# A change to a kernel

A Trainium2 kernel in raw Bass. Each change is traced through the code before it is run; then its result is given, and at the end why.

## The inputs

From the reference program:

~~~python
kernel_name = 'mk_vit_tower_d1_tok_img2048_r4_af148f'
~~~

The reference program's inputs, by name, type and shape:

~~~text
x: float32 [8, 256, 64, 2]
L0_tok_log_dt: float32 [256]
L0_tok_log_w_real: float32 [256, 64]
L0_tok_w_imag: float32 [256, 64]
L0_attn_w_q: float32 [512, 2048]
L0_attn_w_k: float32 [512, 512]
L0_attn_w_v: float32 [512, 512]
L0_attn_w_o: float32 [2048, 512]
L0_ffn_select_weight: float32 [8, 512, 8]
L0_ffn_select_mean_diff: float32 [8, 512]
L0_ffn_imp_center: float32 [8]
L0_ffn_imp_slope: float32 [8]
L0_ffn_lora_update: float32 [8, 512, 8]
L0_ffn_lora_degen: float32 [8, 512, 8]
L0_ffn_bias_w: float32 [8, 512]
L0_ffn_debias_w: float32 [8, 512]
~~~

## The kernel

This version passes the check below. Parts that the changes do not touch are left out, as marked.

~~~python
from contextlib import ExitStack
import numpy as np
import concourse.bass as bass
from concourse import mybir
F32 = mybir.dt.float32
F32R = mybir.dt.float32r
I32 = mybir.dt.int32
ALU = mybir.AluOpType
ACT = mybir.ActivationFunctionType
AX = mybir.AxisListType
P = 128
NB = 8
S = 256
D = 512
NS = 64
NH, NKV, HD = 16, 4, 128
NG = NKV
QH = NH // NKV
KC = D // P
TT = S // P
WC = HD + 2 * HD + QH * HD
# ... lines 22 to 26 left out
NQ = 16
QH8 = P // NQ
# ... lines 29 to 53 left out
NCK = KC + QH
# ... lines 55 to 69 left out
def steps(engine, body, unrolled=()):
# ... lines 71 to 77 left out
def w_width(g):
    return WC if g % 2 == 0 else WC - HD
def key_bank(g, b):
    return 7 if g % 2 == 0 or (isinstance(b, int) and b == 0) else 0
# ... lines 82 to 93 left out
def tower(nc, mix_c, mix_s, log_dt, log_wr, w_im, w_qkv, w_o, w_gate, w_gmul, w_upd, centers, slopes, consts, out):
    v_dram = nc.dram_tensor("later_v", [NB, P, S], F32, kind="Internal").ap()
    x_dram = nc.dram_tensor("mixed", [S, NB, D], F32, kind="Internal").ap()
    top = ExitStack()
    with top:
        def sem(name):
            return top.enter_context(nc.semaphore(name))
# ... lines 101 to 103 left out
        banks = [quad[:, k, :] for k in range(4)]
# ... lines 105 to 114 left out
        wk = sb("w_hi", [P, KC, WC], F32R)
        wl = sb("w_lo", [P, KC, WC], F32R)
# ... lines 117 to 202 left out
        xt_h = sb("xt_hi", [P, NB, KC, S], F32R)
        xt_l = sb("xt_lo", [P, NB, KC, S], F32R)
# ... lines 205 to 233 left out
        def raw_slot(n):
            if n < NCK:
                return n % 2 + (4 if 2 <= n < KC else 0)
            return (n - NCK) % 4
        def raw_chunk(n):
            width = w_width(n // NCK) if n % NCK < KC else D
            k = raw_slot(n)
            if k >= 4:
# ... lines 242 to 251 stand in the diff
            return n + 1 - sum(dve_splits(m) for m in range(n + 1))
        def raw_parts(n):
            return 2 if n % NCK < KC and n // NCK % 2 == 0 else 1
        def raw_turn(n):
            return sum(raw_parts(m) for m in range(n + 1) if raw_slot(m) == raw_slot(n))
        cst_in, par_in, mix_in, gate_in = sem("cst_in"), sem("par_in"), sem("mix_in"), sem("gate_in")
        raw_in = [sem(f"raw_in{k}") for k in range(6)]
        w_hi, w_lo, w_lo_dve = sem("w_hi_done"), sem("w_lo_done"), sem("w_lo_dve_done")
        chain, nrm_parts, nrm_sum = sem("dve_chain"), sem("nrm_parts"), sem("nrm_sum")
        mag_ready, ang_ready, trig_ready = sem("mag_ready"), sem("angles_ready"), sem("trig_ready")
        abs_done, v_done, u_done, rot_done = sem("abs_done"), sem("v_table"), sem("u_table"), sem("rotated_v")
        level_two, wim_in, d_poles, pa_pool, pool_prod, p_mag, p_prod, pa_done, pb_done = (
            sem("level_two"), sem("wim_in"), sem("d_of_poles"), sem("pa_of_pool"), sem("pool_products"), sem("p_times_mag"), sem("p_products"), sem("pa_ready"), sem("pb_ready"))
        left_ready, t2_done = sem("left_ready"), sem("t2_done")
# ... lines 266 to 272 stand in the diff
            sem("early_var"), sem("early_pool"), sem("early_rstd"), sem("early_xn"), sem("early_xt"), sem("early_hi"),
            sem("early_lo"), sem("x_early"))
        pw_done, cw_mm, cw_done = sem("pw_done"), sem("cw_mm"), sem("cw_done")
        ln_st, ln_var, ln_pool, ln_rstd, xn_ready = (
            sem("ln_stats"), sem("ln_var"), sem("ln_pool"), sem("ln_rstd"), sem("xn_ready"))
        xt_ready, xt_hi, xt_lo = sem("xt_ready"), sem("xt_hi_done"), sem("xt_lo_done")
        proj, swapped, kq_cos, rot_sin, kq_rot, kq_hi, kq_lo = (
            sem("proj_ready"), sem("swapped"), sem("kq_cos"), sem("rot_sin"), sem("kq_rotated"), sem("kq_hi_done"),
            sem("kq_lo_done"))
        s_ready, s_masked, p_exp, r_ready, p_norm = (
            sem("scores_ready"), sem("scores_masked"), sem("p_exp"), sem("rinv_ready"), sem("p_norm"))
        tr_ready, pt_hi, pt_lo = sem("tr_ready"), sem("pt_hi_done"), sem("pt_lo_done")
        v_ready, v_hi, v_lo = sem("v_ready"), sem("v_hi_done"), sem("v_lo_done")
        v_next_done, v_stored, v_loaded, ffn_in = sem("v_next_done"), sem("v_stored"), sem("v_loaded"), sem("ffn_in")
        pv_ready, ot_hi, ot_lo = sem("pv_ready"), sem("ot_hi_done"), sem("ot_lo_done")
        o_ready, x_added = sem("o_ready"), sem("x_added")
        f_ready, f_read, gate, e_ready, m_ready = (
            sem("f_ready"), sem("f_read"), sem("gate_chain"), sem("gate_exp"), sem("m_ready"))
        xn_scaled, xn_added, x7_added = sem("xn_scaled"), sem("xn_added"), sem("last_xn_added")
        mt_ready, mt_done, d_ready, out_ready, stored = (
            sem("mt_ready"), sem("mt_done"), sem("d_ready"), sem("out_ready"), sem("stored"))
        block = top.enter_context(nc.Block())
        def half_rows(hh):
            return slice(hh * NS, (hh + 1) * NS)
        def tokens_of(hh, t):
            first = hh * P + t * NS
            return slice(first, first + NS)
        def store_half(engine, bb, t, hh):
            engine.dma_start(out[bb, tokens_of(hh, t), :], x[half_rows(hh), t, bb, :]).then_inc(stored, 16)
        def columns_of(tile, t):
            return tile.rearrange("p (hh t c) -> p t hh c", hh=2, t=TT)[:, t]
        def columns_of_pair(tile, q, t):
            return tile[:, 0, 2 * q:2 * q + 2, :].rearrange("p k (hh t c) -> p k t hh c", hh=2, t=TT)[:, :, t]
        def pair_of(bank):
            return banks[bank][:, 0:S].rearrange("p (k hh c) -> p k hh c", k=2, hh=2)
        def by_rows(tile, j):
            return tile[:].rearrange("p t h (hh c) -> p (h hh) t c", hh=2)[:, 4 * j:4 * j + 4]
# ... lines 310 to 315 left out
        def wait_apart(engine, signal, value, slot):
            engine.wait_ge(signal, value)
            if signal in (ln_var, early_var, r_ready, gate):
                nc.gpsimd.tensor_tensor(spare[:, slot:slot + 1], cst[0:1, 0:1], cst[0:1, 0:1], ALU.add)
            else:
                nc.vector.tensor_copy(spare[:, slot:slot + 1], cst[0:1, 0:1])
        @block.sync
        def _(sp):
            sp.dma_start(lg[:, 0, :], log_dt.rearrange("(hh h) -> hh h", hh=2).unsqueeze(1).to_broadcast(
                [2, NS, P])).then_inc(par_in, 16)
            sp.dma_start(wim[:], w_im).then_inc(wim_in, 16)
            sp.dma_start(cst[:], consts).then_inc(cst_in, 16)
            def load_raw(n):
                g, k = divmod(n, NCK)
                before = [m for m in range(n) if raw_slot(m) == raw_slot(n)]
                if before:
                    wait_split(sp, before[-1])
                elif n >= NCK:
                    sp.wait_ge(xt_ready, 2 * NB)
                if k < KC:
                    sp.dma_start(raw_chunk(n)[:, 0:WC - HD], w_qkv[g, k]).then_inc(raw_in[raw_slot(n)], 16)
                    if g % 2 == 0:
                        sp.dma_start(raw_chunk(n)[:, WC - HD:WC], w_qkv[g + 1, k, :, HD:2 * HD]).then_inc(
                            raw_in[raw_slot(n)], 16)
                else:
                    sp.dma_start(raw_chunk(n), w_o[g, k - KC]).then_inc(raw_in[raw_slot(n)], 16)
            for n in range(KC):
                load_raw(n)
            for hh in range(2):
                rows, cols = slice(hh * NS, (hh + 1) * NS), slice(hh * P, (hh + 1) * P)
                sp.dma_start(cre[rows].rearrange("p q e -> p (q e)"),
                             mix_c[0:NS, cols, :].rearrange("p h c -> p (h c)")).then_inc(mix_in, 16)
                for r in range(2):
                    sp.dma_start(cim[rows, :, r, :],
                                 mix_s[0:NS, cols, :].rearrange("p (q h) c -> p q (h c)", q=NQ)).then_inc(mix_in, 16)
            sp.dma_start(fw_mix[:], w_gate).then_inc(gate_in, 16)
            sp.dma_start(dbs[:], w_gmul).then_inc(gate_in, 16)
            sp.dma_start(ctr[:], centers.unsqueeze(0).to_broadcast([P, NE])).then_inc(gate_in, 16)
            sp.dma_start(slp[:], slopes.unsqueeze(0).to_broadcast([P, NE])).then_inc(gate_in, 16)
            rows = x_dram.rearrange("(hh q m t) c (a j) -> q hh (t c a) m j", hh=2, q=NQ, t=2, j=64)
            def store_mixed(q, s, evacuated):
# ... lines 357 to 362 stand in the diff
            with sp.Fori(0, NQ // 4) as it:
                for s in range(2):
                    store_mixed(it * 2 + s, s, it * 2 + (s + 1))
# ... lines 366 to 383 stand in the diff
            def store_v(g, b):
                sp.wait_ge(v_next_done, (g // 2) * NB + b + 1)
                sp.dma_start(v_dram[b], later).then_inc(v_stored, 16)
            def load_v(g, b):
                sp.wait_ge(v_stored, 16 * (g // 2 + 1) * NB)
                if b:
                    sp.wait_ge(v_lo, g * NB + b)
                sp.dma_start(later, v_dram[b]).then_inc(v_loaded, 16)
            def load_ffn():
                wait_split(sp, NCK * NG - QH)
                sp.dma_start(fw[:], w_gate).then_inc(ffn_in, 16)
                wait_split(sp, NCK * NG - QH + 1)
                sp.dma_start(dw[:], w_upd).then_inc(ffn_in, 16)
# ... lines 397 to 406 left out
            load_raws(KC + 2, NCK)
            store_v(0, 1)
            load_raws(NCK, NCK + 2)
            store_vs(0, 2, NB - 2)
            load_raws(NCK + 2, NCK + KC)
            store_vs(0, NB - 2, NB)
            load_v(1, 0)
            load_raws(NCK + KC, 2 * NCK)
            load_vs(1, 1, 3)
            load_raws(2 * NCK, 2 * NCK + KC)
            load_vs(1, 3, NB)
            load_raws(2 * NCK + KC, 3 * NCK)
            store_vs(2, 0, 2)
            load_raws(3 * NCK, 3 * NCK + KC)
            store_vs(2, 2, NB)
            load_v(3, 0)
            load_raws(3 * NCK + KC, 4 * NCK)
# ... lines 424 to 426 left out
            def store_tile(bb, t, counted, halves=range(2)):
                sp.wait_ge(out_ready, counted)
                for hh in halves:
                    store_half(sp, bb, t, hh)
            with sp.Fori(0, NB - 3) as bb:
# ... lines 432 to 435 left out
            for k, bb in enumerate((NB - 1, NB - 2)):
                for t in range(TT):
                    store_tile(bb, t, 2 * (NB - 2 + k) + t + 1, (0,))
            sp.wait_ge(stored, 16 * 2 * NB * TT)
        @block.gpsimd
        def _(pool):
            def split_lo(n):
                k = n % NCK
                pool.wait_ge(w_hi, n + 1)
                if k < KC:
                    hi, lo = wk[:, k, 0:w_width(n // NCK)], wl[:, k, 0:w_width(n // NCK)]
                else:
                    hi, lo = woh[:, k - KC, :], wol[:, k - KC, :]
                nc.gpsimd.tensor_tensor(lo, raw_chunk(n), hi.bitcast(F32), ALU.subtract).then_inc(w_lo, 1)
            def chunk(q, s):
                grid = lambda t: t.rearrange("p r h (c a) -> p (r h) c a", c=NB)
                nc.gpsimd.tensor_tensor(
                    grid(g2[s][:]),
                    cim[:, q].rearrange("p r (h c) -> p (r h) c", c=NB).unsqueeze(3).to_broadcast([P, 2 * QH8, NB, LE]),
                    pb[:, q].rearrange("p r (h a) -> p (r h) a", a=LE).unsqueeze(2).to_broadcast([P, 2 * QH8, NB, LE]),
                    ALU.mult)
                nc.gpsimd.tensor_tensor(
                    grid(g1[s][:, 1:2]),
                    cre[:, q].rearrange("p (h c) -> p h c", c=NB).unsqueeze(3).to_broadcast([P, QH8, NB, LE]),
                    pa[:, q, 1].rearrange("p (h a) -> p h a", a=LE).unsqueeze(2).to_broadcast([P, QH8, NB, LE]),
# ... lines 461 to 480 left out
            nc.gpsimd.tensor_tensor(flat_level(ang[:, 2]), flat_level(ang[:, 0]), flat_level(rnd[:, 2]),
                                    ALU.subtract).then_inc(ang_ready, 1)
# ... lines 483 to 485 left out
            for k in range(2):
                qs = slice(k * HALF_Q, (k + 1) * HALF_Q)
                m = mag[:, 2].rearrange("p (q h) e -> p q (h e)", q=NQ)[:, qs].unsqueeze(2).to_broadcast(
                    [P, HALF_Q, 2, 64])
                nc.gpsimd.tensor_tensor(ptab[:, qs], ptab[:, qs], m, ALU.mult).then_inc(p_mag, 1)
            def per_pole(t):
                return t[:, HALF_Q * QH8:].rearrange("p (q h) -> p q h", q=HALF_Q).unsqueeze(3).to_broadcast(
                    [P, HALF_Q, QH8, LE])
            second = slice(HALF_Q, NQ)
            grid = lambda t: t.rearrange("p q (h e) -> p q h e", h=QH8)
# ... lines 496 to 504 left out
            for hh in range(2):
                if hh:
                    pool.wait_ge(pb_done, 2)
                with pool.Fori(hh * NQ // 4 or 1, (hh + 1) * NQ // 4) as it:
                    for s in range(2):
                        pool.wait_ge(mixed, it * 2 + (s - 1))
                        chunk(it * 2 + s, s)
            pool.wait_ge(pw_done, KC)
            def early_norm():
                mv, rstd = norm_set(0)["mv"], norm_set(0)["rstd"]
                wait_apart(pool, early_var, 1, 8)
# ... lines 516 to 525 stand in the diff
                nc.gpsimd.tensor_tensor(rstd[:, 1:2], mv[:, 1, 1:2], cst[:, C_EPS:C_EPS + 1], ALU.add).then_inc(ln_pool, 1)
                pool.wait_ge(ln_pool, 1)
                nc.gpsimd.tensor_tensor(rstd[:, 1:2], rstd[:, 1:2], cst[:, C_POW:C_POW + 1], ALU.pow).then_inc(ln_rstd, 1)
            def norm(m):
                rstd = norm_set(m)["rstd"]
                pool.wait_ge(ln_var, m + 1)
                nc.gpsimd.tensor_tensor(rstd, norm_set(m)["mv"][:, :, 1], cst[:, C_EPS:C_EPS + TT], ALU.add).then_inc(ln_pool, 1)
                pool.wait_ge(ln_pool, m + 1)
                nc.gpsimd.tensor_tensor(rstd, rstd, cst[:, C_POW:C_POW + TT], ALU.pow).then_inc(ln_rstd, 1)
            def rotate_sin(s, j):
                view, table, _, _ = rope_view(j)
                pool.wait_ge(swapped, s * 3 + (j + 1))
                nc.gpsimd.tensor_tensor(view(sw), view(sw), table(sinT), ALU.mult).then_inc(rot_sin, 1)
            def kq_rest(s, j):
                _, _, part, flat = rope_view(j)
                pool.wait_ge(kq_hi, s * 3 + (j + 1))
                nc.gpsimd.tensor_tensor(flat(kl), part(kq), flat(kh).bitcast(F32), ALU.subtract).then_inc(kq_lo, 1)
            def rotate(s):
                for j in range(3):
                    rotate_sin(s, j)
# ... lines 546 to 553 stand in the diff
            norm(2)
            rotate_sin(0, 2)
            def add_normed(bb):
                mem = norm_set(NB + bb)
                normed = mem["xn"]
                wait_apart(pool, gate, bb * GATE + GATE, 8)
# ... lines 560 to 565 left out
            def normalise_probs(i):
                for j in range(QH):
                    if j % 2 == 0:
                        wait_apart(pool, r_ready, i * 2 + (j // 2 + 1), 6 + j // 2)
                    for t, cols in ((0, slice(0, P)), (1, slice(P, 3 * P))):
                        last = nc.gpsimd.tensor_scalar(sm[:, j, cols], sm[:, j, cols], rinv[:, 2 * j + t:2 * j + t + 1],
                                                       1.0, ALU.mult, ALU.mult)
                    last.then_inc(p_norm, 1)
            def step(g, b, at):
# ... lines 575 to 583 left out
                if g < NG - 1 and at == NB - 2:
                    for k in range(KC):
                        if not dve_splits((g + 1) * NCK + k):
                            split_lo((g + 1) * NCK + k)
                if at == 0:
                    for k in range(KC, NCK):
                        split_lo(g * NCK + k)
            rotate_sin(1, 0)
            for n in (KC, KC + 1):
                split_lo(n)
# ... lines 594 to 600 left out
            for k in range(KC + 2, NCK):
                split_lo(k)
# ... lines 603 to 625 left out
        def _(act):
            def split_hi(n):
                k = n % NCK
                act.wait_ge(raw_in[raw_slot(n)], 16 * raw_turn(n))
                dst = wk[:, k, 0:w_width(n // NCK)] if k < KC else woh[:, k - KC, :]
                nc.scalar.activation(dst, raw_chunk(n), ACT.Copy).then_inc(w_hi, 1)
# ... lines 632 to 679 left out
            def evacuate(n, s):
                for hh in range(2):
                    last = nc.scalar.activation(st[s][:, hh, :, :].rearrange("p m j -> p (m j)"),
                                                banks[2 * s + hh][:, 0:4 * 64], ACT.Copy)
# ... lines 684 to 698 left out
            for lo, hi in ((1, TURN_AT), (TURN_AT, NQ // 2 - 1)):
                if lo == TURN_AT:
                    turn_p(1)
                with act.Fori(lo, hi) as it:
                    for s in range(2):
# ... lines 704 to 708 left out
                        act.wait_ge(xd_out[s], it * 32)
                        evacuate(it * 2 + s, s)
            for s in range(2):
                act.wait_ge(mixed, NQ - 1 + s)
                act.wait_ge(xd_out[s], (NQ // 2 - 1) * 32)
                evacuate(NQ - 2 + s, s)
            act.wait_ge(cw_mm, 1)
            nc.scalar.activation(cw[:], banks[7][:, 0:FC], ACT.Copy).then_inc(cw_done, 1)
            nc.scalar.activation(rinv[:, 0:1], cst[:, 0:1], ACT.Exp)
            def xt_half(q, t, bank):
                return nc.scalar.activation(columns_of_pair(xt_h, q, t), pair_of(bank), ACT.Copy)
            for q in range(2):
                act.wait_ge(early_xt, q + 1)
                xt_half(q, 0, 5 + q).then_inc(early_hi, 1)
            def xt1(b):
                for q in range(2):
                    act.wait_ge(xt_ready, b * 2 + (q + 1))
                    nc.scalar.activation(xt_h[:, b, 2 * q:2 * q + 2, :].rearrange("p k s -> p (k s)"),
                                         banks[5 + q][:], ACT.Copy).then_inc(xt_hi, 1)
            def xt2(bb, first_bank=5):
                for q in range(2):
                    act.wait_ge(xt_ready, bb * 2 + (2 * NB + q + 1))
                    nc.scalar.activation(xnt[:, 2 * q:2 * q + 2, :].rearrange("p k s -> p (k s)"),
                                         banks[first_bank + q][:], ACT.Copy).then_inc(xt_hi, 1)
            def swap(s, parts=range(3), keys=7):
                for j in parts:
                    view, _, _, _ = rope_view(j)
                    act.wait_ge(proj, s * 3 + (j + 1))
# ... lines 737 to 741 left out
            def round_kq(s, parts=range(3)):
                for j in parts:
                    _, _, part, flat = rope_view(j)
# ... lines 745 to 755 left out
            def keep_next_v(g, b):
                if g % 2 == 0:
                    act.wait_ge(v_ready, b + ((g // 2) * NB + 1))
                    if g or not isinstance(b, int) or b:
                        act.wait_ge(v_stored, b * 16 + 16 * (g // 2) * NB)
                    if g and isinstance(b, int) and b == 0:
                        act.wait_ge(v_lo, g * NB)
# ... lines 763 to 769 stand in the diff
            split_hi(KC)
            swap(0, (2,))
            round_kq(0, (1,))
            split_hi(KC + 1)
            round_kq(0, (2,))
            round_v(0, 0)
# ... lines 776 to 784 left out
            def exponents(i):
                for j in range(QH):
                    act.wait_ge(s_masked, i * 4 + (j + 1))
                    for t, cols in ((0, slice(0, P)), (1, slice(P, 3 * P))):
                        n = 2 * j + t
                        last = nc.scalar.activation(sm[:, j, cols], sm[:, j, cols], ACT.Exp, scale=-1.0,
# ... lines 791 to 800 left out
            def step(g, b, at):
# ... lines 802 to 804 left out
                swap(i + 1, (0,), key_bank(*after))
# ... lines 806 to 815 left out
                if g < NG - 1 and at == NB - 2:
                    act.wait_ge(proj, (8 * (g + 1)) * 3)
                    for k in range(KC):
                        split_hi((g + 1) * NCK + k)
                if at == 0:
                    act.wait_ge(o_ready, 8 * g * 2)
                    for k in range(KC, NCK):
                        split_hi(g * NCK + k)
# ... lines 824 to 839 left out
            for k in range(KC + 2, NCK):
# ... lines 841 to 858 left out
            for t in range(TT):
                act.wait_ge(xt_ready, 2 * (2 * NB - 1) + t + 1)
                nc.scalar.activation(xnt[:, :, t * P:(t + 1) * P], banks[3 + t][:].rearrange("p (k s) -> p k s", k=KC),
                                     ACT.Copy).then_inc(xt_hi, 1)
# ... lines 863 to 873 left out
        def _(dve):
# ... lines 875 to 905 left out
            def reduce_angles(k, src):
                step = ROUND / LE ** k
                link(v.tensor_scalar(flat(rnd[:, k]), flat(src), step, step, ALU.add, ALU.subtract))
                v.tensor_tensor(flat(ang[:, k]), flat(src), flat(rnd[:, k]), ALU.subtract).then_inc(ang_ready, 1)
# ... lines 910 to 956 left out
            v.tensor_copy(d_first, dd[:, :, 0:HALF_Q * QH8]).then_inc(d_poles, 1)
# ... lines 958 to 1002 left out
            for lo, hi in ((1, TURN_AT), (TURN_AT, NQ // 2)):
# ... lines 1004 to 1026 left out
            def norm_stat(src, t):
                v.bn_stats(stats[:, t, :], src(t)).then_inc(ln_st, 1)
            def norm_collect(m):
                wait_apart(dve, ln_st, m * 2 + 2, 4)
                for t in range(TT):
                    last = v.bn_aggr(norm_set(m)["mv"][:, t, :], stats[:, t, :])
                last.then_inc(ln_var, 1)
            def norm_stats(src, m):
                for t in range(TT):
                    norm_stat(src, t)
                norm_collect(m)
            def norm_apply(src, m, second=False):
                mem = norm_set(m)
                dve.wait_ge(ln_rstd, m + 1)
                if second and isinstance(m, int) and m == NB:
                    wait_split(dve, NCK * NG - 1)
                elif second and mem is norm_sets[0]:
                    dve.wait_ge(xn_added, m * 2 - 2 * NB)
                if not isinstance(m, int) or m:
                    dve.wait_ge(xt_ready, m * 2)
                for t in range(TT):
                    last = v.tensor_scalar(mem["xn"][:, t, :], src(t), mem["mv"][:, t, 0:1], mem["rstd"][:, t:t + 1],
                                           ALU.subtract, ALU.mult)
                last.then_inc(xn_ready, 1)
            def tokens(b):
                return lambda t: x[:, t, b, :]
            def xt_rest(b):
                for q in range(2):
                    dve.wait_ge(xt_hi, b * 2 + (q + 1))
                    v.tensor_tensor(xt_l[:, b, 2 * q:2 * q + 2, :].rearrange("p k s -> p (k s)"), banks[5 + q][:],
                                    xt_h[:, b, 2 * q:2 * q + 2, :].rearrange("p k s -> p (k s)").bitcast(F32),
                                    ALU.subtract).then_inc(xt_lo, 1)
            def rope(s, j, keys=7):
                view, table, _, _ = rope_view(j)
# ... lines 1061 to 1063 left out
            def rope_add(s, j):
                view, _, _, _ = rope_view(j)
# ... lines 1066 to 1068 left out
            def v_rest(g, s):
                dve.wait_ge(v_hi, s + 1)
                v.tensor_tensor(vl[:], v_of(0) if g % 2 == 0 else v_next[:], vh[:].bitcast(F32),
                                ALU.subtract).then_inc(v_lo, 1)
            def half_apply(t):
                mem = norm_set(0)
                return v.tensor_scalar(mem["xn"][:, t, :], x[:, t, 0, :], mem["mv"][:, t, 0:1], mem["rstd"][:, t:t + 1],
                                       ALU.subtract, ALU.mult)
# ... lines 1077 to 1102 stand in the diff
                dve.wait_ge(kq_hi, s * 3 + (j + 1))
                v.tensor_tensor(flat(kl), part(kq), flat(kh).bitcast(F32), ALU.subtract).then_inc(kq_lo, 1)
            rope(0, 0)
            dve.wait_ge(x_third, 64)
            norm_stats(tokens(2), 2)
            rope(0, 1)
# ... lines 1109 to 1120 left out
            def gate_read(bb, bank=0):
                dve.wait_ge(cw_done, 1)
                dve.wait_ge(f_ready, bb + 1)
                read_gates(norm_set(NB + bb), banks[bank][:].rearrange("p (t c) -> p t c", t=TT), TT)
            def read_gates(mem, f, tiles):
                v.tensor_tensor(mem["gu"], f[:, :, 0:64], cw[:, 0:64].unsqueeze(1).to_broadcast([P, tiles, 64]), ALU.subtract)
                v.scalar_tensor_tensor(mem["score"], f[:, :, 64:72], -2.0,
                                       cw[:, 64:72].unsqueeze(1).to_broadcast([P, tiles, NE]), ALU.mult, ALU.add)
                v.tensor_tensor(mem["gm"], f[:, :, 72:FC], cw[:, 72:FC].unsqueeze(1).to_broadcast([P, tiles, 64]),
                                ALU.subtract).then_inc(f_read, 1)
# ... lines 1131 to 1138 left out
            def gate_scores(bb, mem=None, tiles=TT):
# ... lines 1140 to 1150 left out
                then(v.tensor_tensor(z, z, ctr[:].unsqueeze(1).to_broadcast([P, tiles, NE]), ALU.subtract))
# ... lines 1152 to 1160 left out
            def last_scores(bb, mem, f, tiles):
# ... lines 1162 to 1164 left out
                v.tensor_tensor(gu, f[:, :, 0:64], cw[:, 0:64].unsqueeze(1).to_broadcast([P, tiles, 64]), ALU.subtract)
# ... lines 1166 to 1174 left out
                then(v.tensor_tensor(z, z, ctr[:].unsqueeze(1).to_broadcast([P, tiles, NE]), ALU.subtract))
                then(v.tensor_tensor(z, z, slp[:].unsqueeze(1).to_broadcast([P, tiles, NE]), ALU.mult))
                assert n[0] == GATE_Z
                v.tensor_tensor(mem["gm"], f[:, :, 72:FC], cw[:, 72:FC].unsqueeze(1).to_broadcast([P, tiles, 64]),
                                ALU.subtract)
# ... lines 1180 to 1214 left out
            def attn_rest(i, j, first_bank=1):
                dve.wait_ge(ot_hi, i * 2 + (j + 1))
                v.tensor_tensor(by_rows(otl, j), natural(banks[first_bank + j]), by_rows(oth, j).bitcast(F32),
                                ALU.subtract).then_inc(ot_lo, 1)
            def masked_scores(i, first=False, v_group=None):
                for j in range(QH):
                    wait_apart(dve, s_ready, i * 4 + (j + 1), j)
                    for t, cols, m in ((0, slice(0, P), mask[:, P:2 * P]), (1, slice(P, 3 * P), mask)):
                        n = 2 * j + t
                        last = v.tensor_tensor_reduce(out=sm[:, j, cols], in0=banks[3 + j][:, cols], in1=m,
# ... lines 1225 to 1235 left out
            def probs_rest(i):
                for j in range(3):
                    dve.wait_ge(pt_hi, i * 3 + (j + 1))
                    v.tensor_tensor(ptl[:, j, :], banks[5 + j][:], pth[:, j, :].bitcast(F32),
                                    ALU.subtract).then_inc(pt_lo, 1)
            def step(g, b, at):
                i = b + 8 * g
                masked_scores(i, v_group=g)
                if needs_norm1(g, at):
                    norm_stats(tokens(b + 3), b + 3)
                if needs_ffn(g, at):
                    norm_apply(tokens(b - 2), b + (NB - 2), second=True)
                reciprocals(i)
                rope(i + 1, 0, key_bank(*step_after(g, b, at)))
# ... lines 1250 to 1259 left out
                rope(i + 1, 2)
                rope_add(i + 1, 2)
                probs_rest(i)
                if needs_norm1(g, at):
                    norm_apply(tokens(b + 3), b + 3)
                if needs_ffn(g, at):
# ... lines 1266 to 1276 stand in the diff
                    norm_stats(tokens(b - 1), b + (NB - 1))
                attn_rest(i, 0)
            masked_scores(0, True)
            reciprocals(0, (0,))
            v_rest(0, 0)
            norm_apply(tokens(2), 2)
# ... lines 1283 to 1291 left out
            dve.wait_ge(x_rest, 16 * 4 * 5)
            norm_stats(tokens(3), 3)
            norm_apply(tokens(3), 3)
# ... lines 1295 to 1299 left out
            norm_apply(tokens(NB - 3), 2 * NB - 3, second=True)
# ... lines 1301 to 1304 left out
            norm_stat(tokens(NB - 2), 0)
# ... lines 1306 to 1308 left out
            norm_stat(tokens(NB - 2), 1)
            norm_collect(2 * NB - 2)
            gate_read(NB - 3, 2)
            attn_rest(last, 0, 0)
            norm_apply(tokens(NB - 2), 2 * NB - 2, second=True)
# ... lines 1314 to 1316 left out
            def last_stats(t):
                dve.wait_ge(x_added, 2 * last + t + 1)
                norm_stat(tokens(NB - 1), t)
                wait_apart(dve, ln_st, 2 * (2 * NB - 1) + t + 1, 4)
                v.bn_aggr(norm_set(2 * NB - 1)["mv"][:, t, :], stats[:, t, :]).then_inc(tile_var, 1)
            def last_apply(t):
                mem = norm_set(2 * NB - 1)
                dve.wait_ge(tile_rstd, t + 1)
                v.tensor_scalar(mem["xn"][:, t, :], x[:, t, NB - 1, :], mem["mv"][:, t, 0:1], mem["rstd"][:, t:t + 1],
                                ALU.subtract, ALU.mult).then_inc(tile_xn, 1)
# ... lines 1327 to 1348 left out
        def _(pe):
            mmul = nc.tensor.matmul
            def split_product(dst, parts, start=True, stop=True):
                n = len(parts)
                for k, (lh, ll, rh, rl) in enumerate(parts):
                    mmul(dst, lh, rh, start=start and k == 0, stop=False, skip_group_check=True)
                    mmul(dst, ll, rh, start=False, stop=False, skip_group_check=True)
                    last = mmul(dst, lh, rl, start=False, stop=stop and k == n - 1, skip_group_check=True)
                return last
            def chunk(s):
                for m in range(QH8 // 2):
                    for k, (g, r) in enumerate(((g1, 0), (g1, 1), (g2, 0), (g2, 1))):
                        for t in range(2):
                            for hh in range(2):
                                rows = slice(hh * NS, (hh + 1) * NS)
                                last = mmul(banks[2 * s + hh][t * 64:(t + 1) * 64, m * 64:(m + 1) * 64],
                                            g[s][rows, r, 2 * m + t, :], bt[s][rows, r, 2 * m + t, :],
                                            start=m == 0 and k == 0, stop=m == QH8 // 2 - 1 and k == 3,
                                            skip_group_check=True)
                last.then_inc(mixed, 1)
            def lead(s):
                pair = lambda t: t[s][0:NS, 0, 0:2, :].rearrange("p h e -> p (h e)")
                mmul(banks[2 * s][:, 4 * P - 2:4 * P], pair(g1), pair(bt)[:, 0:2], start=True, stop=True, skip_group_check=True)
            def keep_warm(count, bank=0, width=512):
                for _ in range(count):
                    mmul(banks[bank][:, 0:width], ident, cst[:, 0:width], start=True, stop=True)
            pe.wait_ge(cst_in, 16)
            pe.wait_ge(v_done, 1)
            keep_warm(5)
            with pe.Fori(0, NQ // 2) as it:
# ... lines 1379 to 1387 left out
            for k in range(KC):
                last = mmul(banks[7][:, 0:FC], ones[:], pw[:, k, 0:FC], start=k == 0, stop=k == KC - 1)
            last.then_inc(cw_mm, 1)
            pe.wait_ge(banks_free, 2 + NQ)
            keep_warm(2)
            def half_transposes(t, in_banks, done):
                for q in range(2):
                    for k in range(2):
                        col = (2 * q + k) * P
                        last = nc.tensor.transpose(banks[in_banks[q]][:, k * P:(k + 1) * P], xn[:, t, col:col + P], ident)
# ... lines 1398 to 1404 stand in the diff
                    for k in range(2):
                        for t in range(TT):
                            col = (2 * q + k) * P
                            if natural:
                                dst = columns_of(banks[first_bank + q][:, k * S:(k + 1) * S], t)
                            else:
                                dst = banks[first_bank + q][:, k * S + t * P:k * S + (t + 1) * P]
                            last = nc.tensor.transpose(dst, normed[:, t, col:col + P], ident)
                    last.then_inc(xt_ready, 1)
            def w_parts(b, first):
                cols = slice(first, first + HD)
                return [(wk[:, k, cols], wl[:, k, cols], xt_h[:, b, k, :], xt_l[:, b, k, :]) for k in range(KC)]
            def project_k(g, b):
                split_product(banks[key_bank(g, b)][:, 0:S], w_parts(b, 0)).then_inc(proj, 1)
            def project_k_by_chunks(g, b):
                parts = w_parts(b, 0)
                for k in range(KC - 1):
                    pe.wait_ge(w_lo, first_of_pool(g * NCK + k))
                    split_product(banks[key_bank(g, b)][:, 0:S], parts[k:k + 1], start=k == 0, stop=False)
                wait_split(pe, g * NCK + KC - 1)
                split_product(banks[key_bank(g, b)][:, 0:S], parts[KC - 1:], start=False).then_inc(proj, 1)
            def project_q(g, b, j):
                for h in range(2):
                    last = split_product(banks[1 + j][:, h * S:(h + 1) * S], w_parts(b, (2 + 2 * j + h) * HD))
                last.then_inc(proj, 1)
            def project_v(g, b):
                pair = lambda w, k: w[:, k, HD:].rearrange("p (n c) -> p n c", c=HD)[:, 0:6:5, :]
                for t in range(TT):
                    rows = slice(t * P, (t + 1) * P)
                    last = split_product(banks[0][:, t * 2 * HD:(t + 1) * 2 * HD].rearrange("p (n c) -> p n c", c=HD),
                                         [(xt_h[:, b, k, rows], xt_l[:, b, k, rows], pair(wk, k), pair(wl, k))
# ... lines 1436 to 1453 left out
            def gate_tile(t, bank):
                for k in range(KC):
                    last = mmul(banks[bank][:, t * S:t * S + FC], xnt[:, k, t * P:(t + 1) * P], fw[:, k, :],
# ... lines 1457 to 1468 left out
            def update_tile(rows, bank):
                mmul(banks[bank][:], rows, dw[:], start=True, stop=True).then_inc(d_ready, 1)
# ... lines 1471 to 1474 left out
            def out_heads(t, bank, heads):
                parts = [(oth[:, t, h, :], otl[:, t, h, :], woh[:, h, :], wol[:, h, :])
                         for h in heads]
                return split_product(banks[bank][:], parts, start=heads[0] == 0, stop=heads[-1] == QH - 1)
            def out_product(i):
                for t in range(TT):
                    out_heads(t, 3 + t, range(QH)).then_inc(o_ready, 1)
            pe.wait_ge(cst_in, 16)
            def first_tokens(b):
                pe.wait_ge(xn_ready, b + 1)
                pe.wait_ge(xt_lo, 2 * b)
# ... lines 1486 to 1501 stand in the diff
            project_v(0, 0)
            pe.wait_ge(xt_lo, 4)
            pe.wait_ge(swapped, 1)
            pe.wait_ge(kq_cos, 1)
            project_k(0, 1)
            def scores(i, first=False, no_output=False):
                pe.wait_ge(kq_lo, i * 3 + 2)
                for j in range(QH):
# ... lines 1510 to 1516 left out
                    mmul(bank[:, 0:P], kq[:, 1 + j, 0:P], kq[:, 0, 0:P], start=True, stop=True, skip_group_check=True)
                    qs = slice(S + j * P, S + (j + 1) * P)
                    split_product(bank[:, P:3 * P], [(kh[:, qs], kl[:, qs], kh[:, 0:S], kl[:, 0:S])]).then_inc(s_ready, 1)
# ... lines 1520 to 1530 left out
            def attend(i, first_bank=1):
                pe.wait_ge(pt_lo, i * 3 + 3)
                pe.wait_ge(v_lo, i + 1)
                for j in range(2):
                    split_product(banks[first_bank + j][:], [(vh[:, 0, :], vl[:, 0, :], pth[:, j, :], ptl[:, j, :])], stop=False)
                    second = banks[first_bank + j][:].rearrange("p (h s) -> p h s", h=2)[:, :, P:S]
                    cols = slice(j * S, (j + 1) * S)
                    split_product(second, [(vh[:, 1, :], vl[:, 1, :], pth[:, 2, cols].rearrange("p (h s) -> p h s", h=2),
                                            ptl[:, 2, cols].rearrange("p (h s) -> p h s", h=2))],
                                  start=False).then_inc(pv_ready, 1)
            def step(g, b, at):
                i = b + 8 * g
                scores(i, no_output=g == 0 and at == 1)
                def between():
                    if needs_xt(g, at):
                        pe.wait_ge(xn_ready, b + 3)
                        pe.wait_ge(s_masked, i * 4 + 4)
                        transpose_tokens(b + 2)
                    if needs_ffn(g, at):
                        pe.wait_ge(xn_ready, b + (NB - 1))
# ... lines 1551 to 1557 left out
                def gate_part():
                    if at == 2:
                        pe.wait_ge(ffn_in, 32)
                    pe.wait_ge(xt_hi, b * 2 + (2 * NB - 2))
# ... lines 1562 to 1564 left out
                if g == 0 and at < NB - 1:
                    pe.wait_ge(xt_lo, b * 2 + 4)
# ... lines 1567 to 1574 left out
                if needs_xt(g, at):
                    pe.wait_ge(xt_lo, b * 2 + 6)
# ... lines 1577 to 1579 left out
                if at == 1:
                    wait_split(pe, g * NCK + NCK - 1)
# ... lines 1582 to 1593 left out
            pe.wait_ge(xn_ready, 3)
# ... lines 1595 to 1600 left out
            pe.wait_ge(xt_lo, 6)
# ... lines 1602 to 1604 left out
            keep_warm(1, 3)
# ... lines 1606 to 1616 left out
            pe.wait_ge(xn_ready, 2 * NB - 2)
# ... lines 1618 to 1624 left out
            pe.wait_ge(xt_hi, 2 * (2 * NB - 2))
# ... lines 1626 to 1633 left out
            pe.wait_ge(xn_ready, 2 * NB - 1)
# ... lines 1635 to 1637 left out
            def last_transposes(t):
# ... lines 1639 to 1642 left out
                last_part.then_inc(xt_ready, 1)
            last_transposes(0)
            pe.wait_ge(xt_hi, 2 * (2 * NB - 1))
            gate_product(NB - 2, 0)
            last_transposes(1)
            for t in range(TT):
                pe.wait_ge(xt_hi, 2 * (2 * NB - 1) + t + 1)
                last_part = gate_tile(t, 1)
            last_part.then_inc(f_ready, 1)
# ... lines 1652 to 1658 stand in the diff
                mm_rows(NB - 2 + k, 1 + 6 * k)
            keep_warm(1, 4, S)
            for k, in_banks in ((1, (3, 4)), (0, (2, 0))):
                pe.wait_ge(mt_done, NB - k)
                pe.wait_ge(out_ready, 2 * (NB - 3))
                for t in range(TT):
                    update_tile(mt_both[:, k * S + t * P:k * S + (t + 1) * P], in_banks[t])
def kernel(x, L0_tok_log_dt, L0_tok_log_w_real, L0_tok_w_imag, L0_attn_w_q, L0_attn_w_k, L0_attn_w_v, L0_attn_w_o,
# ... lines 1667 to 1674 left out
    wk = a(L0_attn_w_k).reshape(KC, P, NG, HD).transpose(2, 0, 1, 3)
# ... lines 1676 to 1678 left out
    arrays = {
# ... lines 1680 to 1682 left out
        "log_wr": a(L0_tok_log_w_real).reshape(2, P, NS).transpose(0, 2, 1).reshape(P, P),
        "w_im": a(L0_tok_w_imag).reshape(2, P, NS).transpose(0, 2, 1).reshape(P, P),
        "w_qkv": np.concatenate([wk, wv, wq], axis=-1),
# ... lines 1686 to 1705 left out
~~~

## The check

Each version is built for the chip and then run in the instruction-level simulator with its race detector on. The run must end, and the outputs must be finite and agree with the reference within bounds. A version can fail by a data race, a semaphore race, a deadlock, NaN or inf, wrong values, a read of memory that it has not written, or a refusal by the build. The simulator fills memory that was never written with NaN and refuses most reads of bytes that still belong to an earlier tile. The race detector takes semaphore waits and drains, with what follows from them, as order. Queue order serves between TensorE's matmuls and transposes, except in the row-tile case below; on another engine it does not order a compute instruction's write after an earlier compute instruction's read, whatever the distance. It also counts as data races, when nothing orders them, two engines on one PSUM bank and 32-partition quadrant, reads included; two matmuls from different row tiles of one tiling mode into one bank and quadrant; and two Pool instructions in which different Q7 cores both read or both write the same 16 partitions, the cores being counted from each operand's start partition. A wait on an engine's compute instruction covers its earlier compute instructions. Most reads of SBUF or PSUM bytes last written under another tensor's name are refused, padding included.

## Change 1, to the kernel above

~~~diff
--- before.py
+++ after.py
@@ -242,10 +242,11 @@
                 return raw_more[:, k - 4, 0:width]
             return raw[:, k, 0:width] if k < 2 else norm_mem[:, (k - 2) * WC:(k - 2) * WC + width]
         def dve_splits(n):
-            return n >= NCK and n % NCK == KC - 1
+            return n < KC or n % NCK == KC - 1
         def wait_split(engine, n):
             by_dve = sum(dve_splits(m) for m in range(n + 1))
-            engine.wait_ge(w_lo, n + 1 - by_dve)
+            if n + 1 - by_dve:
+                engine.wait_ge(w_lo, n + 1 - by_dve)
             if by_dve:
                 engine.wait_ge(w_lo_dve, by_dve)
         def first_of_pool(n):
@@ -266,7 +267,8 @@
         b_ready, edges, g1_ready, g2_ready, mixed, banks_free, xd_out = (
             sem("b_ready"), sem("b_edges"), sem("g1_ready"), sem("g2_ready"), sem("mixed_ready"), sem("banks_free"),
             [sem("xd_out0"), sem("xd_out1")])
-        x_first, x_second, x_third, x_rest = sem("x_first"), sem("x_second"), sem("x_third"), sem("x_rest")
+        x_first, x_ahead, x_second, x_third, x_rest = (
+            sem("x_first"), sem("x_ahead"), sem("x_second"), sem("x_third"), sem("x_rest"))
         tile_var, tile_eps, tile_rstd, tile_xn = (
             sem("last_tile_var"), sem("last_tile_eps"), sem("last_tile_rstd"), sem("last_tile_xn"))
         early_var, early_pool, early_rstd, early_xn, early_xt, early_hi, early_lo, x_early = (
@@ -357,6 +359,11 @@
                 sp.wait_ge(banks_free, 2 + evacuated)
                 for hh in range(2):
                     sp.dma_start(rows[q, hh], st[s][:, hh, :, :]).then_inc(xd_out[s], 16)
+            def load_first(rows):
+                for hh in range(2):
+                    to, of = half_rows(hh), tokens_of(hh, 1)
+                    sp.dma_start(x[to.start + rows.start:to.start + rows.stop, 1, 0, :],
+                                 x_dram[of.start + rows.start:of.start + rows.stop, 0, :]).then_inc(x_first, 16)
             def load_tokens(t, b, done):
                 for hh in range(2):
                     sp.dma_start(x[half_rows(hh), t, b, :], x_dram[tokens_of(hh, t), b, :]).then_inc(done, 16)
@@ -366,18 +373,23 @@
             for s in range(2):
                 sp.wait_ge(xd_out[s], 16 * 2 * (NQ // 4))
             load_tokens(0, 0, x_early)
-            for b, done in ((1, x_second), (2, x_third), (3, x_rest), (4, x_rest), (5, x_rest), (6, x_rest), (7, x_rest)):
+            for b, done in ((1, x_ahead), (2, x_third), (3, x_rest), (4, x_rest), (5, x_rest), (6, x_rest)):
                 q = NQ // 2 + b - 1
                 store_mixed(q, q % 2, q + 1)
                 load_tokens(0, b, done)
+            store_mixed(NQ - 2, 0, NQ - 1)
+            for s in range(2):
+                sp.wait_ge(xd_out[s], 16 * 2 * (NQ // 2 - 1))
+            load_first(slice(0, NS - 2 * QH8))
             store_mixed(NQ - 1, 1, NQ)
             for s in range(2):
                 sp.wait_ge(xd_out[s], 16 * 2 * (NQ // 2))
-            load_tokens(1, 0, x_first)
+            load_first(slice(NS - 2 * QH8, NS))
             load_tokens(1, 1, x_second)
             load_tokens(1, 2, x_third)
             load_raw(KC)
             load_raw(KC + 1)
+            load_tokens(0, NB - 1, x_rest)
             for b in range(3, NB):
                 load_tokens(1, b, x_rest)
             later = v_next[:].rearrange("p t d -> p (t d)")
@@ -516,10 +528,7 @@
                 nc.gpsimd.tensor_scalar(rstd[:, 0:1], mv[:, 0, 1:2], EPS, 1.0, ALU.add, ALU.mult).then_inc(early_pool, 1)
                 pool.wait_ge(early_pool, 1)
                 nc.gpsimd.tensor_tensor(rstd[:, 0:1], rstd[:, 0:1], cst[:, C_POW:C_POW + 1], ALU.pow).then_inc(early_rstd, 1)
-            split_lo(0)
             early_norm()
-            for n in range(1, KC - 1):
-                split_lo(n)
             def second_norm():
                 mv, rstd = norm_set(0)["mv"], norm_set(0)["rstd"]
                 pool.wait_ge(ln_var, 1)
@@ -546,8 +555,6 @@
                 for j in range(3):
                     kq_rest(s, j)
             second_norm()
-            pool.wait_ge(xn_ready, 1)
-            split_lo(KC - 1)
             norm(1)
             rotate_sin(0, 0)
             rotate_sin(0, 1)
@@ -763,7 +770,7 @@
                     nc.scalar.activation(v_next[:], v_of(1), ACT.Copy).then_inc(v_next_done, 1)
             for q in range(2):
                 act.wait_ge(xt_ready, q + 1)
-                xt_half(q, 1, (7, 3)[q]).then_inc(xt_hi, 1)
+                xt_half(q, 1, (4, 3)[q]).then_inc(xt_hi, 1)
             swap(0, range(2))
             xt1(1)
             round_kq(0, (0,))
@@ -1077,26 +1084,37 @@
             def half_rest(q, t, bank):
                 return v.tensor_tensor(columns_of_pair(xt_l, q, t), pair_of(bank), columns_of_pair(xt_h, q, t).bitcast(F32),
                                        ALU.subtract)
+            def split_lo(n):
+                k, cols = n % NCK, slice(0, w_width(n // NCK))
+                dve.wait_ge(w_hi, n + 1)
+                v.tensor_tensor(wl[:, k, cols], raw_chunk(n), wk[:, k, cols].bitcast(F32), ALU.subtract).then_inc(w_lo_dve, 1)
             dve.wait_ge(x_early, 32)
             norm_stat(tokens(0), 0)
             wait_apart(dve, ln_st, 1, 4)
             v.bn_aggr(norm_set(0)["mv"][:, 0, :], stats[:, 0, :]).then_inc(early_var, 1)
+            split_lo(0)
             dve.wait_ge(early_rstd, 1)
             half_apply(0).then_inc(early_xn, 1)
+            split_lo(1)
+            split_lo(2)
             for q in range(2):
                 dve.wait_ge(early_hi, q + 1)
                 half_rest(q, 0, 5 + q).then_inc(early_lo, 1)
-            dve.wait_ge(x_first, 32)
+            split_lo(3)
+            dve.wait_ge(x_ahead, 32)
+            norm_stat(tokens(1), 0)
+            dve.wait_ge(x_first, 64)
             norm_stat(tokens(0), 1)
-            wait_apart(dve, ln_st, 2, 4)
+            wait_apart(dve, ln_st, 3, 4)
             v.bn_aggr(norm_set(0)["mv"][:, 1, :], stats[:, 1, :]).then_inc(ln_var, 1)
             dve.wait_ge(ln_rstd, 1)
             half_apply(1).then_inc(xn_ready, 1)
             for q in range(2):
                 dve.wait_ge(xt_hi, q + 1)
-                half_rest(q, 1, (7, 3)[q]).then_inc(xt_lo, 1)
-            dve.wait_ge(x_second, 64)
-            norm_stats(tokens(1), 1)
+                half_rest(q, 1, (4, 3)[q]).then_inc(xt_lo, 1)
+            dve.wait_ge(x_second, 32)
+            norm_stat(tokens(1), 1)
+            norm_collect(1)
             norm_apply(tokens(1), 1)
             def kq_rest(s, j):
                 _, _, part, flat = rope_view(j)
@@ -1266,11 +1284,7 @@
                     gates(b - 2)
                 add_output(i - 1, (b - 1) if at else NB - 1, (0,))
                 if g < NG - 1 and at == NB - 2:
-                    n = (g + 1) * NCK + KC - 1
-                    dve.wait_ge(w_hi, n + 1)
-                    cols = slice(0, w_width(g + 1))
-                    v.tensor_tensor(wl[:, KC - 1, cols], raw_chunk(n), wk[:, KC - 1, cols].bitcast(F32),
-                                    ALU.subtract).then_inc(w_lo_dve, 1)
+                    split_lo((g + 1) * NCK + KC - 1)
                 add_output(i - 1, (b - 1) if at else NB - 1, (1,))
                 if needs_norm2(g, at):
                     wait_apart(dve, x_added, i * 2, 5)
@@ -1398,7 +1412,7 @@
                     last.then_inc(done, 1)
             pe.wait_ge(early_xn, 1)
             half_transposes(0, (5, 6), early_xt)
-            keep_warm(4)
+            keep_warm(6)
             def transpose_tokens(m, first_bank=5, natural=True):
                 normed = norm_set(m)["xn"]
                 for q in range(2):
@@ -1486,16 +1500,20 @@
                 transpose_tokens(b)
             pe.wait_ge(cw_done, 1)
             pe.wait_ge(xn_ready, 1)
-            half_transposes(1, (7, 3), xt_ready)
+            half_transposes(1, (4, 3), xt_ready)
             keep_warm(1)
-            wait_split(pe, KC - 2)
+            wait_split(pe, KC - 1)
+            pe.wait_ge(early_hi, 2)
+            pe.wait_ge(xt_hi, 2)
+            first_keys, parts = banks[key_bank(0, 0)][:, 0:S], w_parts(0, 0)
+            for k, (lh, ll, rh, _) in enumerate(parts):
+                mmul(first_keys, lh, rh, start=k == 0, stop=False, skip_group_check=True)
+                mmul(first_keys, ll, rh, start=False, stop=False, skip_group_check=True)
             pe.wait_ge(early_lo, 2)
             pe.wait_ge(xt_lo, 2)
-            pe.wait_ge(cw_done, 1)
-            first_keys, parts = banks[key_bank(0, 0)][:, 0:S], w_parts(0, 0)
-            split_product(first_keys, parts[:KC - 1], stop=False)
-            wait_split(pe, KC - 1)
-            split_product(first_keys, parts[KC - 1:], start=False).then_inc(proj, 1)
+            for k, (lh, _, _, rl) in enumerate(parts):
+                last = mmul(first_keys, lh, rl, start=False, stop=k == KC - 1, skip_group_check=True)
+            last.then_inc(proj, 1)
             project_q(0, 0, 0)
             first_tokens(1)
             project_q(0, 0, 1)
@@ -1652,7 +1670,7 @@
             update_tile(mt[:, P:2 * P], 3)
             update_rows(NB - 3)
             update_product(NB - 3)
-            keep_warm(3, 4)
+            keep_warm(2, 4)
             pe.wait_ge(m_ready, NB - 1)
             pe.wait_ge(mt_done, NB - 2)
             for k in (1, 0):
~~~

### Trace

1. Diff in order.
- `dve_splits` now covers n = 0..3 and n % 8 == 3; `wait_split` skips a zero wait on `w_lo`.
- New semaphore `x_ahead`.
- New `load_first` moves part of `x[.., 1, 0, :]` and increments `x_first`.
- SP order: block 1, t=0 signals `x_ahead`; q=14 is stored separately; block 0, t=1 arrives in two pieces; block 7, t=0 is loaded later.
- Pool loses `split_lo(0..3)` and a wait on `xn_ready`.
- ACT and DVE read bank 4 instead of 7 for the q=0 second half.
- DVE gains `split_lo` and an early `norm_stat(tokens(1), 0)`, and its thresholds change.
- PE: `keep_warm` counts, bank 4 for transposes, and first keys reordered into hi/lo passes.

2. Split counts. For n=0..3, `by_dve` is 1..4 and the `w_lo` part is 0, so it is skipped. For n=4 the wait is `w_lo` 1, `w_lo_dve` 4; for n=7 it is 4 and 4. For n=8, `first_of_pool` gives 9-4=5, and Pool issues 4,5,6,7,8, so the fifth increment is chunk 8. For n=11, `by_dve`=5, and DVE's fifth increment is `split_lo((g + 1) * NCK + KC - 1)` at g=0. n=19 gives 6 and n=27 gives 7. Every printed count agrees.

3. Can a raw slot be overwritten under DVE's read? Slots are 0,1,4,5 for n=0..3, then 0,1,0,1. `load_raw(4)` calls `wait_split(sp, 0)`, that is `w_lo_dve` ≥ 1; `load_raw(5)` waits for 2. The DVE split has itself waited for `w_hi` n+1, so ACT's read is covered as well. n=6 follows chunk 4 with `w_lo` 1. Slots 4 and 5 are not reused. DVE sees the DMA through ACT's `raw_in` wait.

4. Is the moved split legal and equal? `slice(0, w_width(0))` is 896 columns. `raw_chunk(n)` and `wk[...]` both start at partition 0, so the Trainium skill's hang over inputs in different quadrants does not arise. The operation and dtypes are those of the removed inline code in `step`. There n // NCK = g+1, giving the same width.

5. Does DVE block on ACT in a cycle? `split_lo(0)` precedes `half_apply(0)`, which PE needs for `early_xt`, which ACT awaits. If ACT issued `split_hi(0..3)` after `early_xt`, this would hang. The printed ACT lines from the final evacuation to `split_hi(KC)` contain none of the four, so they lie in the left-out part before. That part is not shown in full. The old Pool also ran `split_lo(0)` before `early_norm`, on which the same `early_rstd` chain hung, so `w_hi` 1 was already needed there. Chunks 1 and 2 come after `early_xn`, but before DVE's `half_rest`, and chunk 3 before its second-half `half_rest`; ACT's early and second-half code contains no split, so they too must precede it.

6. Does the first x load read unwritten DRAM? Each q supplies 8 tokens per half. Rows 0..47 of t=1 are in-half tokens 64..111, so q=8..13. The loop now stores q=8..13, then 14. The wait is `xd_out[s]` ≥ 32*7 = 224. For s=1, seven stores (q=1..13) have been issued, so 224 is full completion. For s=0, eight have been issued, q=14 included: can q=14's increments fill the count for q=12? The skill warns about this for two in-flight DMAs on one semaphore. `store_mixed(14)` first waits `banks_free` 17, and ACT evacuates q=14 only after `act.wait_ge(xd_out[s], (NQ // 2 - 1) * 32)`, which is 224. With `banks_free` meaning evacuation done (its increment is left out), q=12 had landed before q=14 was issued. That closes it.

7. The second piece: rows 48..63, tokens 112..127, q=14 and 15, loaded after both semaphores reach 256. Partitions are 0..47 and 64..111, then 48..63 and 112..127, so all of t=1 is covered. The stores of q=14 and 15 touch tokens 112..127, disjoint from the first read. `x_first` totals 4*16=64, as awaited.

8. Other x counts. `x_ahead` gets 32. `x_second` now gets 32 and DVE awaits 32. `x_third` stays at 64. `x_rest` gets t=0 blocks 3..6 and 7, plus t=1 blocks 3..7: 10*2*16=320, equal to 16*4*5. Block 7 arrives later but before that total. Whether `x[.., 1, 0]` overlays a mixing buffer is in left-out lines.

9. Statistics. `ln_st` goes: block 0 t0 is 1, block 1 t0 is 2, block 0 t1 is 3, block 1 t1 is 4. The waits are 1, 3 and, in `norm_collect(1)`, 1*2+2=4. Does block 1's write to `stats[:, 0, :]` race the earlier `bn_aggr` read? That `bn_aggr` increments `early_var`, Pool waits for it, and DVE waits for `early_rstd` before going on. Closed. Writing `stats[:, 1, :]` again follows `ln_rstd` 1, which depends on the `bn_aggr` of that slot. Block 1's t0 statistics are untouched until collected, and later indices remain 2m+2.

10. Removed Pool wait on `xn_ready` 1. The next Pool work is `norm(1)`, which waits `ln_var` 2, incremented on DVE after `half_apply(1)`; the wait covers earlier DVE work. `rotate_sin(0, 0)` waits `swapped` 1. Neither needs the lost wait.

11. PSUM. The new bank 4 is written by `half_transposes(1, (4, 3), ...)`. The printed mixing matmuls use banks 0..3, the early halves use 5 and 6, and cw uses 7, so no printed earlier use of 4 exists. ACT reads it after `xt_ready` 1 and DVE after `xt_hi` 1, while PE writes bank 3. The next writer of bank 4 is scores at 3+j, after DVE's chain and PE's own `xt_lo` 2. Bank 7's last reader was ACT's cw copy, closed by `pe.wait_ge(cw_done, 1)`. `keep_warm(6)` writes bank 0 after `banks_free` 18.

12. First keys. Pass one reads `wk`, `wl` and `xt_h` for all 256 columns: `w_lo_dve` 4 (which implies `w_hi` 4), `early_hi` 2 and `xt_hi` 2 cover both column halves and both q. Pass two reads `xt_l` after `early_lo` 2 and `xt_lo` 2. Only k=0 of pass one has start; no other matmul enters bank 7 between, so the twelve products accumulate. One `proj` increment remains. DVE reaches `early_lo` and `xt_lo` without needing `proj`, so no cycle appears.

13. Does DVE write `wl` too soon? Pool used to write it after all its chunks; DVE now writes chunk 0 possibly while Pool works on q=15. `wl` is made by its own `sb("w_lo", ...)` line; any overlay would be in left-out code. The tail `keep_warm(2, 4)` only drops one dummy product.

14. Weighing: every printed count and handoff closes. The riskiest access is `load_first(slice(0, 48))` behind a count that q=14 might fill. It is closed by ACT's wait for 224 before evacuating q=14, together with `banks_free`. Residual doubt is hidden overlays of `x` or `wl`. The forecast is a pass.

Verdict before the run: it passes the check (chance of passing: 80 in 100).

### Result

The version passed the check. It also gave the right result on a Trainium2 chip.

## Why change 1 passed

A near version failed with a data race:

~~~text
PsumBankConflict: PSUM bank conflict (core 0): PE WRITE(bank7) and the earlier DVE READ(bank7) both use PSUM bank 7, partitions 0-31, and nothing orders them: the earlier instruction is DVE instruction #158 and engine PE is only synchronized with DVE instructions through #157.
Prior Instruction I-3026 : DVE TensorTensor wait:S[xt_hi_done]>=1 out=[dt.float32r@xt_lo_set+64:[[8192, 128], [128, 4], [1, 64]]] in=[dt.float32@bank7_set:[[512, 128], [1, 256]], dt.float32@xt_hi_set+64:[[8192, 128], [128, 4], [1, 64]]] op=AluOpType.subtract  update:S[xt_lo_done]++1
[cut]
~~~

From that version to this one:

~~~diff
--- before.py
+++ after.py
@@ -771,5 +771,5 @@
             for q in range(2):
                 act.wait_ge(xt_ready, q + 1)
-                xt_half(q, 1, (7, 3)[q]).then_inc(xt_hi, 1)
+                xt_half(q, 1, (4, 3)[q]).then_inc(xt_hi, 1)
             swap(0, range(2))
             xt1(1)
@@ -1112,5 +1112,5 @@
             for q in range(2):
                 dve.wait_ge(xt_hi, q + 1)
-                half_rest(q, 1, (7, 3)[q]).then_inc(xt_lo, 1)
+                half_rest(q, 1, (4, 3)[q]).then_inc(xt_lo, 1)
             dve.wait_ge(x_second, 32)
             norm_stat(tokens(1), 1)
@@ -1501,5 +1501,5 @@
             pe.wait_ge(cw_done, 1)
             pe.wait_ge(xn_ready, 1)
-            half_transposes(1, (7, 3), xt_ready)
+            half_transposes(1, (4, 3), xt_ready)
             keep_warm(1)
             wait_split(pe, KC - 1)
~~~

The riskiest point is the reordered first keys product. The high and low weight passes write `banks[key_bank(0, 0)]`, bank 7, once `pe.wait_ge(early_hi, 2)` and `pe.wait_ge(xt_hi, 2)` hold; `pe.wait_ge(xt_lo, 2)` now comes only before the third pass. ACT's read of the transposes is covered by `xt_hi`, but DVE's `half_rest` reads the same PSUM half after `xt_hi` and reports only through `xt_lo`.

In the near version the q=0 half lay in bank 7 (`(7, 3)[q]`). The message names that pair's DVE side: I-3026, a subtract reading bank7, waiting on `xt_hi_done` and incrementing `xt_lo_done`. PE was synchronised only through DVE instruction #157, one short of #158. The PE write is not named in full; it is likely the first matmul into `first_keys`. The rule, that two engines on one bank and quadrant need an order, comes from the check, the message and the Trainium skill's PSUM page.

Here `half_transposes(1, (4, 3), xt_ready)`, with the matching ACT and DVE lines, puts that half in bank 4. Bank 7's last earlier reader is then ACT's cw copy, closed by `pe.wait_ge(cw_done, 1)`. Before the change the (7, 3) placement was safe because `pe.wait_ge(xt_lo, 2)` stood before every product of the first keys into bank 7.

The trace in hindsight. Step 11 decided it: it moves the q=0 half to bank 4 and closes bank 7 with `cw_done`. Step 12 adds the early passes' waits. Neither says outright that those passes precede `xt_lo`, and so would meet DVE's read had bank 7 stayed; step 14 ranked `load_first` as riskiest instead. 

Step 5 rests on left-out ACT lines for `split_hi(0..3)`. Step 6 leans on the unseen increment of `banks_free`. Steps 8 and 13 left overlays of `x` and `wl` open. The pass settles these doubts for the simulator, and the chip run gave the right result.

To carry over. When a matmul group is reordered so that its first PSUM write comes before a wait it used to follow, list every engine that still reads that bank under the moved wait, the second reader that signals only through it included.
